# A change to a kernel

A Trainium2 kernel in raw Bass. Each change is traced through the code before it is run; then its result is given, and at the end why.

## The inputs

From the reference program:

~~~python
kernel_name = 'mk_seq_preln_d4_jaxref_r8_3aa8cc'
~~~

The reference program's inputs, by name, type and shape:

~~~text
L0_attn_x: float32 [2, 1024, 128]
L0_attn_gamma_in: float32 [128]
L0_attn_Wq: float32 [128, 1024]
L0_attn_Wk: float32 [128, 1024]
L0_attn_Wv: float32 [128, 1024]
L0_attn_gnn_w: float32 [2, 64, 64]
L0_attn_gnn_b: float32 [2, 64]
L0_attn_lin_w: float32 [64, 64]
L0_attn_lin_b: float32 [64]
L0_attn_Wo: float32 [1024, 128]
L0_attn_gamma_out: float32 [128]
L0_ffn_W1: float32 [128, 512]
L0_ffn_b1: float32 [512]
L0_ffn_quantum_phases: float32 [512]
L0_ffn_quantum_weights_real: float32 [512]
L0_ffn_quantum_weights_imag: float32 [512]
L0_ffn_W2: float32 [512, 128]
L0_ffn_b2: float32 [128]
L1_attn_w_qkv: float32 [192, 128]
L1_attn_w_out: float32 [128, 64]
L1_attn_b_out: float32 [128]
L1_ffn_Wg: float32 [128, 8]
L1_ffn_bg: float32 [8]
L1_ffn_W1: float32 [8, 128, 128]
L1_ffn_b1: float32 [8, 128]
L1_ffn_W2: float32 [8, 128, 128]
L1_ffn_b2: float32 [8, 128]
L2_attn_wg_w: float32 [128, 128]
L2_attn_wg_b: float32 [128]
L2_attn_wq_w: float32 [128, 128]
L2_attn_wq_b: float32 [128]
L2_attn_wk_w: float32 [128, 128]
L2_attn_wk_b: float32 [128]
L2_attn_wv_w: float32 [128, 128]
L2_attn_wv_b: float32 [128]
L2_attn_out_w: float32 [128, 128]
L2_attn_out_b: float32 [128]
L2_ffn_router_w: float32 [8, 128]
L2_ffn_wg: float32 [8, 128, 512]
L2_ffn_wu: float32 [8, 128, 512]
L2_ffn_wd: float32 [8, 512, 128]
L3_attn_W_in: float32 [128, 512]
L3_attn_conv_w: float32 [256, 4]
L3_attn_conv_b: float32 [256]
L3_attn_W_x: float32 [256, 40]
L3_attn_W_dt: float32 [8, 256]
L3_attn_b_dt: float32 [256]
L3_attn_A_log: float32 [256, 16]
L3_attn_D: float32 [256]
L3_attn_W_out: float32 [256, 128]
L3_ffn_gate_w: float32 [8, 128]
L3_ffn_gate_b: float32 [8]
L3_ffn_expert_bias: float32 [8]
L3_ffn_w1: float32 [8, 128, 512]
L3_ffn_b1: float32 [8, 512]
L3_ffn_w2: float32 [8, 512, 128]
L3_ffn_b2: float32 [8, 128]
~~~

## The kernel

This version passes the check below. Parts that the changes do not touch are left out, as marked.

~~~python
from contextlib import ExitStack
import concourse.bass as bass
from concourse import mybir
ALU = mybir.AluOpType
ACT = mybir.ActivationFunctionType
F32 = mybir.dt.float32
F32R = mybir.dt.float32r
BF16 = mybir.dt.bfloat16
I32 = mybir.dt.int32
AX_X = mybir.AxisListType.X
P = 128
NB = 2
SEQ = 1024
TOK = NB * SEQ
# ... lines 15 to 18 left out
    def __init__(self, sem, start=0):
        self.sem = sem
# ... lines 21 to 24 left out
    def then_wait(self, eng, ins):
        self.mark(ins)
        eng.wait_ge(self.sem, self.n)
# ... lines 28 to 30 left out
def spread(ap, shape):
    return ap.unsqueeze(len(ap.shape)).broadcast_to(shape)
def ln_stats(dve, step, work, src, tiles, waits=None):
    st, mv, ve = work["stats"], work["mv"], work["ve"]
# ... lines 35 to 43 left out
def ln_rstd(dve, step, work, tiles):
    ve, sd, y, z = work["ve"], work["sd"], work["rstd"], work["newton"]
# ... lines 46 to 62 left out
    def sb(n, shape, dt=F32):
        return ctx.enter_context(nc.sbuf_tensor(f"{name}_{n}", shape, dt))
    def pb(n, shape, dt=F32):
        return ctx.enter_context(nc.psum_tensor(f"{name}_{n}", shape, dt))
    def sem(n):
        used.append(nc.alloc_semaphore(f"{name}_{n}"))
        return used[-1]
    return sb, pb, sem
def prenorm(nc, name, x, xnT, ident, rounds=1, gamma=None, xn_keep=None, loads=(), gate=None):
    with ExitStack() as ctx:
        sb, pb, sem = scope(nc, ctx, name)
        xn = xn_keep if xn_keep is not None else sb("xn", [P, TT, P])
        work = ln_work(sb, name, TT)
        bank = [pb(f"turned{n}", [P, 4, P]) for n in range(4)]
        step_done, ve_ready, root_ready = sem("step"), sem("ve_ready"), sem("root_ready")
# ... lines 78 to 85 left out
        def _(dve):
            step = Count(step_done)
            src = x
            for r in range(rounds):
                ln_stats(dve, step, work, src, TT).then_inc(ve_ready, 1)
                dve.wait_ge(root_ready, r + 1)
                ln_rstd(dve, step, work, TT)
                for t in range(TT):
                    ins = dve.tensor_scalar(xn[:, t, :], src[:, t, :], work["mv"][:, t, 0:1],
                                            work["rstd"][:, t:t + 1], ALU.subtract, ALU.mult)
# ... lines 96 to 102 left out
        def _(act):
            for r in range(rounds):
                act.wait_ge(ve_ready, r + 1)
                act.activation(work["sd"][:, :], work["ve"][:, :], ACT.Sqrt).then_inc(root_ready, 1)
            for g in range(4):
                act.wait_ge(turned_ready, g + 1)
                act.activation(xnT[:, g * 512:(g + 1) * 512], bank[g][:, :, :].rearrange("p a b -> p (a b)"),
                               ACT.Copy, scale=1.0 if gamma is None else gamma).then_inc(kept, 1)
# ... lines 111 to 130 left out
def l0_attention(nc, d, x, xnT, ident, const):
    with ExitStack() as ctx:
        sb, pb, sem = scope(nc, ctx, "l0a")
# ... lines 134 to 157 left out
        S = sb("S", [P, ST * 2, DH])
# ... lines 159 to 169 left out
        work = ln_work(sb, "l0o", ST)
# ... lines 171 to 197 left out
        def half(t, c):
# ... lines 199 to 219 left out
        def _(sp):
            for dst, src in ((maskf, d["cmask"]), (wo, d["wo"]), (go, d["gout"].partition_broadcast(P)),
                             (gnnb[0], d["gnn_row"][0:1, :].partition_broadcast(P)),
                             (gnnb[1], d["gnn_row"][1:2, :].partition_broadcast(P))):
# ... lines 224 to 237 left out
            def load(rows):
                sp.dma_start(wp[:, 0:3 * P], d["wqkv"][rows, :]).then_inc(w_in, 16)
                sp.dma_start(wvT[:, :], d["wvT"][rows, :]).then_inc(w_in, 16)
            def weights(rows, u):
                sp.wait_ge(vw_ready, u * 2)
                load(rows)
# ... lines 244 to 254 left out
        def _(pool):
# ... lines 256 to 269 left out
            def body(g, prev, nb):
# ... lines 271 to 285 left out
                for c in range(2):
                    pool.tensor_tensor(heads8(T, c), VW[:, 4 * c:4 * c + 4, :].rearrange("p a (h w) -> p (a h) w", w=DH),
                                       spread(small[:, 3, 8 * c:8 * c + 8], [P, 8, DH]), ALU.mult).then_inc(t1a_done, 1)
# ... lines 289 to 291 left out
                for c in range(2):
                    pool.wait_ge(gelu1_done, g * 2 + (c + 1))
                    t = slice(4 * c, 4 * c + 4)
                    pool.tensor_tensor(heads8(G, c), F1[:, t, :].rearrange("p a (h w) -> p (a h) w", w=DH),
                                       spread(small[:, 2, 8 * c:8 * c + 8], [P, 8, DH]), ALU.mult).then_inc(own_done, 1)
# ... lines 297 to 304 left out
        def _(act):
            def keep_hi(src, dst, ready, kept, scale, u):
                act.wait_ge(ready, u + 1)
                for h in range(2):
                    act.activation(dst[0:DH, h, :], src[h * DH:(h + 1) * DH, :], ACT.Copy, scale=scale).then_inc(kept, 1)
            def keep_comp(u):
                act.wait_ge(comp_ready, u + 1)
                act.activation(wp[:, 3 * P:4 * P], turn[:, 0:P], ACT.Copy).then_inc(comp_kept, 1)
            def keep_v(u):
                for c in range(2):
# ... lines 315 to 318 left out
                    act.activation(VH[:, t, :], v[:, :, 0:P], ACT.Copy).then_inc(v_kept, 1)
                    act.activation(VW[:, t, :], v[:, :, P:2 * P], ACT.Copy).then_inc(vw_kept, 1)
            def keep_mrows(u):
                for h in range(2):
                    act.wait_ge(mrow_ready, u * 2 + (h + 1))
                    act.activation(Q2[DH:W65, h, :], ring[h][0:1, :], ACT.Copy, scale=-1.0).then_inc(mrow_kept, 1)
# ... lines 325 to 330 left out
            def keep_ft(n, c):
                act.wait_ge(fturned, n * 2 - (1 - c))
                act.activation(half(FT, c), turn[:, :], ACT.Copy).then_inc(ft_kept, 1)
# ... lines 334 to 337 left out
            def body(g, prev, nb):
                for n in range(2 * ST):
# ... lines 340 to 348 left out
                    if n == 13:
                        act.wait_ge(agg1_ready, g * 2 + 1)
                        act.activation(half(UT, 0), agg[0][:, :], ACT.Copy).then_inc(ut_kept, 1)
# ... lines 352 to 357 left out
                act.activation(half(UT, 1), agg[1][:, :], ACT.Copy).then_inc(ut_kept, 1)
# ... lines 359 to 365 left out
                for c in range(2):
# ... lines 367 to 369 left out
                    act.activation(half(UT, c), agg[c][:, :], ACT.Copy).then_inc(u2_kept, 1)
# ... lines 371 to 376 left out
            def last(b):
                act.wait_ge(ve_ready, b + 1)
                act.activation(work["sd"][:, :], work["ve"][:, :], ACT.Sqrt).then_inc(root_ready, 1)
            for_units(act, first, body, tail, last)
        @block.tensor
        def _(pe):
# ... lines 383 to 388 left out
            def project(dst, part, b, ready):
                for c in range(2):
                    mm = pe.matmul(half(dst, c), wp[:, part * P:(part + 1) * P],
# ... lines 392 to 402 left out
            def row_scores(u, *which):
                for n in which:
# ... lines 405 to 408 left out
                    elif n == 1:
# ... lines 410 to 516 left out
            def mix(n, c):
# ... lines 518 to 526 left out
                mm = pe.matmul(prod[:, :], lin[:, :], half(FT, c), start=False, stop=True, skip_group_check=True)
# ... lines 528 to 538 left out
            def body(g, prev, nb):
                for jt in range(ST):
# ... lines 541 to 543 left out
                    if prev is not None:
                        if jt == 0:
                            turn_f(g, 0)
                        elif jt == 1:
                            mix(g, 0)
                        elif jt == 2:
                            turn_f(g, 1)
                        elif jt == 3:
                            mix(g, 1)
                    elif jt == 0:
# ... lines 554 to 615 left out
        def _(dve):
# ... lines 617 to 661 left out
            def scaled(g, c, ready, done):
                dve.wait_ge(ready, g * 2 + (c + 1))
                dve.tensor_tensor(heads8(S, c), as_heads(prod), spread(small[:, 0, 8 * c:8 * c + 8], [P, 8, DH]),
                                  ALU.mult).then_inc(done, 1)
            def out1(g, c):
                scaled(g, c, p1_ready, s1a_done)
                dve.wait_ge(uturned, g * 2 + (c + 1))
                dve.tensor_tensor(heads8(AO, c), as_heads(turn), spread(small[:, 1, 8 * c:8 * c + 8], [P, 8, DH]),
# ... lines 670 to 713 left out
            def last(b):
# ... lines 715 to 721 left out
                ln_stats(dve, step, work, Y, ST).then_inc(ve_ready, 1)
                dve.wait_ge(root_ready, b + 1)
                ln_rstd(dve, step, work, ST)
                for it in range(ST):
                    step.mark(dve.tensor_scalar(Y[:, it, :], Y[:, it, :], work["mv"][:, it, 0:1],
                                                  work["rstd"][:, it:it + 1], ALU.subtract, ALU.mult))
# ... lines 728 to 743 left out
def l0_ffn(nc, d, x, xnT):
    F = d["f0_w1"].shape[1]
    FC = F // P
    with ExitStack() as ctx:
        sb, pb, sem = scope(nc, ctx, "l0f")
# ... lines 749 to 755 left out
        outp = [pb(f"outp{n}", [P, 4, P]) for n in range(2)]
# ... lines 757 to 763 left out
        def _(sp):
            for dst, src in ((w1, d["f0_w1"]), (vec, d["f0_vec"]), (w2, d["f0_w2"]), (b2, d["f0_b2"].partition_broadcast(P))):
# ... lines 766 to 800 left out
        def _(dve):
# ... lines 802 to 823 left out
            def add(g):
# ... lines 825 to 827 left out
                dve.tensor_tensor(s, outp[g % 2][:, :, :], s, ALU.add).then_inc(out_kept, 1)
# ... lines 829 to 837 left out
        def _(pe):
            pe.wait_ge(w_in, 64)
            def down(g):
                if g >= 2:
                    pe.wait_ge(out_kept, g - 1)
                for c in range(FC):
                    pe.wait_ge(act_ready, FC * g + c + 1)
                    for t in range(4):
                        mm = pe.matmul(outp[g % 2][:, t, :], a[:, g % 2, c, t * P:(t + 1) * P], w2[:, c, :],
# ... lines 847 to 856 left out
def l1_attention(nc, d, x, xnT, ident):
    DI = d["a1_out"].shape[0]
    scale = DI ** -0.5
    with ExitStack() as ctx:
        sb, pb, sem = scope(nc, ctx, "l1a")
# ... lines 862 to 886 left out
        def _(sp):
            for dst, src in ((wqkv[:, :], d["a1_qkv"]), (maskf[:, :], d["cmask"]), (wout[0:DI, :], d["a1_out"]),
                             (wout[DI:2 * DI, :], d["a1_out"]), (bout[:, :], d["a1_bout"].partition_broadcast(P))):
# ... lines 890 to 906 left out
        def _(act):
            for b in range(2):
                act.wait_ge(q_ready, b + 1)
                act.activation(qa[0:DI, b, :], ring[b][0:DI, :], ACT.Copy, scale=scale).then_inc(q_kept, 1)
            for b in range(2):
                act.wait_ge(mrow_ready, b + 1)
                act.activation(qa[DI:DI + 1, b, :], ring[b][0:1, :], ACT.Copy, scale=-1.0).then_inc(mrow_kept, 1)
# ... lines 914 to 918 left out
            for it in range(ST):
                act.wait_ge(at_ready, it + 1)
                act.activation(AT[:, it, :], agg[2 + it % 2][:, 0:P], ACT.Copy).then_inc(at_kept, 1)
# ... lines 922 to 1007 left out
        def _(dve):
# ... lines 1009 to 1031 left out
            for it in range(ST):
# ... lines 1033 to 1035 left out
                dve.tensor_tensor(AO[:, it, :, :], a[:, :, 0:DI], spread(rs[:, it, :], [P, 2, DI]), ALU.mult).then_inc(ao_ready, 1)
# ... lines 1037 to 1042 left out
def first_best(dve, step, pick, score, best, rank, prio, shape):
    step.then_wait(dve, dve.tensor_reduce(best, score, AX_X, ALU.max))
    step.then_wait(dve, dve.tensor_tensor(rank, score, spread(best, shape), ALU.is_ge))
    step.then_wait(dve, dve.tensor_tensor(rank, rank, prio, ALU.mult))
    step.then_wait(dve, dve.tensor_reduce(best, rank, AX_X, ALU.max))
    step.then_wait(dve, dve.tensor_tensor(pick, rank, spread(best, shape), ALU.is_equal))
def gate_top1(nc, name, d, keys, x, ident, pick, norm):
    wkey, bkeys, b2key = keys
    with ExitStack() as ctx:
        sb, pb, sem = scope(nc, ctx, name)
# ... lines 1053 to 1058 left out
        loads = [(wg, d[wkey]), (b2, d[b2key]), (prio, d["prio"].partition_broadcast(P))]
        norm(loads + [(t, d[k].partition_broadcast(P)) for t, k in zip(bias, bkeys)], (wg, lg))
# ... lines 1061 to 1081 left out
        def _(act):
            for g in range(4):
                act.wait_ge(pt_ready, g + 1)
                act.activation(pickT[:, 4 * g:4 * g + 4, :], pt[g % 2][:, :, :], ACT.Copy).then_inc(pt_kept, 1)
# ... lines 1086 to 1101 left out
def experts_dense(nc, name, kind, d, keys, x, xnT, cw):
# ... lines 1103 to 1106 left out
    with ExitStack() as ctx:
        sb, pb, sem = scope(nc, ctx, name)
# ... lines 1109 to 1114 left out
        outp = [pb(f"outp{n}", [P, 4, P]) for n in range(2)]
# ... lines 1116 to 1119 left out
        func = {"gelu": ACT.Gelu, "relu": ACT.Relu, "silu": ACT.Silu}[kind]
# ... lines 1121 to 1148 left out
        def _(pe):
            def body(i, j):
# ... lines 1151 to 1159 left out
                def downf(g):
                    m = 4 * j + g
                    wait(pe, out_added, i * 8 + m - 1)
                    for c in range(FC):
                        pe.wait_ge(act_ready, i * 8 * FC + m * FC + c + 1)
                        for t in range(4):
                            mm = pe.matmul(outp[g % 2][:, t, :], a[:, g % 2, c, t * P:(t + 1) * P], down[j][:, c, :],
# ... lines 1167 to 1188 left out
        def _(dve):
            def body(i, j):
# ... lines 1191 to 1200 left out
                def downf(g):
                    m = 4 * j + g
                    dve.wait_ge(out_ready, i * 8 + m + 1)
                    for t in range(4):
                        s = x[:, 4 * g + t, :]
                        w = cw[:, 4 * g + t, :][:, bass.ds(i * 2 + j, 1)]
                        ins = dve.scalar_tensor_tensor(s, outp[g % 2][:, t, :], w, s, ALU.mult, ALU.add)
# ... lines 1208 to 1210 left out
def l2_attention(nc, d, x, xnT, ident):
    NH = 16
    W = 3 * P + 1
    with ExitStack() as ctx:
        sb, pb, sem = scope(nc, ctx, "l2a")
# ... lines 1216 to 1220 left out
        QT, qroom = sb("QT", [P, TOK]), sb("qroom", [P, TOK])
# ... lines 1222 to 1227 left out
        outp = [pb(f"outp{n}", [P, 4, P]) for n in range(2)]
# ... lines 1229 to 1237 left out
        def _(sp):
            for dst, src in ((wkgv, d["a2_wkgv"]), (bkgv, d["a2_bkgv"].partition_broadcast(P)), (wq, d["a2_wq"]),
                             (bq, d["a2_bq"]), (heads, d["heads"]), (wo, d["a2_wo"]), (bo, d["a2_bo"].partition_broadcast(P))):
# ... lines 1241 to 1248 left out
        def _(pe):
# ... lines 1250 to 1275 left out
            def project(g):
# ... lines 1277 to 1279 left out
                for t in range(4):
                    mm = pe.matmul(outp[g % 2][:, t, :], OT[:, 4 * g + t, :], wo[:, :], start=True, stop=True)
# ... lines 1282 to 1301 left out
        def _(act):
# ... lines 1303 to 1313 left out
            for g in range(4):
                act.wait_ge(ot_ready, g + 1)
                act.activation(OT[:, 4 * g:4 * g + 4, :], qp[g % 2][:, :].rearrange("p (t w) -> p t w", t=4),
                               ACT.Copy).then_inc(ot_kept, 1)
        @block.vector
        def _(dve):
# ... lines 1320 to 1343 left out
            def add(g):
                dve.wait_ge(out_ready, g + 1)
                s = x[:, 4 * g:4 * g + 4, :]
                dve.tensor_tensor(s, outp[g % 2][:, :, :], s, ALU.add).then_inc(out_added, 1)
            dve.wait_ge(bo_added, 1)
            for n in range(TT // 2):
# ... lines 1350 to 1354 left out
                for t in range(2):
                    ins = dve.tensor_tensor(O[:, 2 * n + t, :].rearrange("p (h w) -> p h w", h=NH),
                                            ps[:, t, 0:P].rearrange("p (h w) -> p h w", h=NH),
                                            spread(z[:, 2 * n + t, :], [P, NH, P // NH]), ALU.mult)
# ... lines 1359 to 1365 left out
CAP = int(1.25 * TOK / NE)
SLOTS = NE * CAP
SJ = SLOTS // P
ROW = P + 2
YROWS = 2 * TOK + SLOTS
BITS = 12
BIG = 1 << BITS
def l2_moe(nc, d, x, xnT, ident, norm):
    with ExitStack() as ctx:
        sb, pb, sem = scope(nc, ctx, "moe")
# ... lines 1376 to 1379 left out
        slots = nc.dram_tensor("moe_slots", (SLOTS + 2 * TOK, ROW), F32, kind="Internal").ap()
        Y = nc.dram_tensor("moe_Y", (YROWS, P), F32, kind="Internal").ap()
        w_in, slots_set, y_set = sem("w_in"), sem("slots_set"), sem("y_set")
        with ExitStack() as early:
# ... lines 1384 to 1387 left out
            norm(XR[0][:, :, 0:P], [(wr, d["f2_router"]), (prio, d["prio"].partition_broadcast(P)), (digits, d["digits"]),
# ... lines 1389 to 1391 left out
def route_slots(nc, d, ident, lg, prio, digits, same, pickrow, XR, XS, idx, W, slots, Y, w_in, slots_set, y_set):
    R = P // NE
    DIGITS = 8
    with ExitStack() as ctx:
        sb, pb, sem = scope(nc, ctx, "rt")
# ... lines 1397 to 1401 left out
        WR, keep, cum = (sb(n, [P, TOK]) for n in ("WR", "keep", "cum"))
        zeros = sb("zeros", [P, TOK])
# ... lines 1404 to 1423 left out
        def _(sp):
# ... lines 1425 to 1428 left out
            for k in range(2):
                y = Y[k * TOK:(k + 1) * TOK, :].rearrange("(p r) w -> p (r w)", p=P)
                sp.dma_start(y, zeros[:, :]).then_inc(y_set, 16)
            sp.wait_ge(blank_ready, 1)
            rows = slots[0:SLOTS, :].rearrange("(j p) w -> p j w", p=P)
            sp.dma_start(rows, XS[:, :, :]).then_inc(slots_set, 16)
# ... lines 1435 to 1437 left out
        def _(pool):
# ... lines 1439 to 1449 left out
            for k in range(2):
                pool.tensor_scalar(XR[k][:, :, P + 1], tokid[:, :], float(k * TOK), None, ALU.add).then_inc(ids_made, 1)
            pool.iota(XS[:, :, P + 1], pattern=[[P, SJ]], base=2 * TOK, channel_multiplier=1,
# ... lines 1453 to 1456 left out
        def _(pe):
# ... lines 1458 to 1467 left out
            for half in range(2):
                pe.wait_ge(pk_ready, half + 1)
                for t in range(half * TT // 2, (half + 1) * TT // 2):
                    mm = pe.matmul(pp[:, t, :], cum[:, t * P:(t + 1) * P], pickrow[:, :], start=True, stop=True)
            mm = pe.transpose(lastp, cum[:, TOK - 1:TOK].broadcast_to([P, P]), ident[:, :])
            mm.then_inc(pp_ready, 1)
        @block.scalar
        def _(act):
            act.wait_ge(exp_in, 1)
            act.activation(prob[:, :, :], prob[:, :, :], ACT.Exp).then_inc(exp_done, 1)
            for g in range(4):
                act.wait_ge(wt_ready, g + 1)
                act.activation(WR[:, g * 512:(g + 1) * 512], wt[g][:, :], ACT.Copy).then_inc(wr_kept, 1)
        @block.vector
        def _(dve):
# ... lines 1483 to 1488 left out
            dve.tensor_tensor(prob[:, :, :], lg[:, :, :], spread(best[:, :], shape), ALU.subtract).then_inc(exp_in, 1)
# ... lines 1490 to 1492 left out
            step.then_wait(dve, dve.tensor_tensor(prob[:, :, :], prob[:, :, :], spread(tot[:, :], shape), ALU.mult))
# ... lines 1494 to 1501 left out
            step.then_wait(dve, dve.tensor_tensor(prob[:, :, :], prob[:, :, :], spread(tot[:, :], shape), ALU.mult))
            dve.tensor_copy(wide[:, :, :].rearrange("p t (e r) -> p (t e) r", r=R),
                            spread(prob[:, :, :].rearrange("p t e -> p (t e)"), [P, TT * NE, R])).then_inc(wide_ready, 1)
            dve.wait_ge(wr_kept, 4)
            dve.wait_ge(pool_step, 6)
            for k in range(DIGITS):
# ... lines 1508 to 1514 left out
                elif k == 1:
                    for c in range(2):
                        step.mark(dve.tensor_reduce(XR[c][:, :, P], kept2[:, c, :, :], AX_X, ALU.add))
                elif k == 2:
                    step.mark(dve.tensor_tensor(prod2[:, :, :, :], picks[:, :, :, :],
                                                base[:, :].unsqueeze(1).unsqueeze(1).broadcast_to(both), ALU.mult))
                elif k == 3:
# ... lines 1522 to 1530 left out
            half = TOK // 2
            dve.tensor_tensor_scan(cum[:, 0:half], keep[:, 0:half], zeros[:, 0:half], 0.0, ALU.add, ALU.add).then_inc(pk_ready, 1)
            dve.wait_ge(pk_ready, 1)
            dve.tensor_tensor_scan(cum[:, half:TOK], keep[:, half:TOK], zeros[:, half:TOK], cum[:, half - 1:half],
# ... lines 1535 to 1562 left out
def expert_slots(nc, x, ident, XR, XS, idx, W, slots, Y, w_in, slots_set, y_set):
    FC = 4
    with ExitStack() as ctx:
        sb, pb, sem = scope(nc, ctx, "e2")
# ... lines 1567 to 1573 left out
        outp = [pb(f"outp{n}", [P, 4, P]) for n in range(4)]
# ... lines 1575 to 1597 left out
        def _(sp):
            sp.wait_ge(put, 16 * 2 * TT)
            for g in range(SJ // 4):
                rows = slots[g * 512:(g + 1) * 512, :].rearrange("(j p) w -> p j w", p=P)
                sp.dma_start(XS[:, 4 * g:4 * g + 4, :], rows).then_inc(rows_in[g], 16)
            sp.wait_ge(sent, 16 * SJ)
            for g in range(4):
                for k in range(2):
                    y = Y[k * TOK + g * 512:k * TOK + (g + 1) * 512, :].rearrange("(t p) w -> p t w", p=P)
                    sp.dma_start(back[:, k, 4 * g:4 * g + 4, :], y).then_inc(back_in[g], 16)
        @block.tensor
        def _(pe):
            for g in range(SJ // 4):
# ... lines 1611 to 1613 left out
                for t in range(4):
                    mm = pe.transpose(outp[g % 4][:, t, :], XS[:, 4 * g + t, 0:P], ident[:, :])
# ... lines 1616 to 1626 left out
            def down(e):
                pe.wait_ge(act_ready, (e + 1) * FC)
                for j, s0, s1 in tiles_of(e):
# ... lines 1630 to 1632 left out
                    for c in range(FC):
                        mm = pe.matmul(outp[j % 4][r, 0, :], a[:, e % 2, c, s0 - e * CAP:s1 - e * CAP],
# ... lines 1635 to 1646 left out
        def _(act):
            for g in range(SJ // 4):
                act.wait_ge(turned, g + 1)
                act.activation(XT[:, g * 512:(g + 1) * 512], outp[g % 4][:, :, :].rearrange("p a b -> p (a b)"),
                               ACT.Copy).then_inc(turn_kept, 1)
# ... lines 1652 to 1656 left out
        def _(dve):
# ... lines 1658 to 1671 left out
            def weigh(e):
                for j in range(SJ):
                    if done_by[j] == e:
                        dve.wait_ge(out_ready, j + 1)
                        dve.tensor_scalar(eo[:, j, :], outp[j % 4][:, 0, :], XS[:, j, P:P + 1], None, ALU.mult).then_inc(out_kept, 1)
            for e in range(NE):
                mult(e)
                if e:
                    weigh(e - 1)
            weigh(NE - 1)
# ... lines 1682 to 1688 left out
TJ = (TOK + NE * (P - 1)) // P
F3 = 4
def l3_moe(nc, d, x, xnT, ident, out, norm):
    with ExitStack() as ctx:
        sb, pb, sem = scope(nc, ctx, "me3")
# ... lines 1694 to 1701 left out
        slots = nc.dram_tensor("me3_slots", (TJ * P, ROW), F32, kind="Internal").ap()
        Y = nc.dram_tensor("me3_Y", (TOK + TJ * P, P), F32, kind="Internal").ap()
        w1_in, w2_in, slots_set = sem("w1_in"), sem("w2_in"), sem("slots_set")
        with ExitStack() as early:
# ... lines 1706 to 1710 left out
            norm(XR[:, :, 0:P], [(wg, d["f3_wg"]), (prio, d["prio"].partition_broadcast(P)), (before, d["before"]),
                                 (bias[0], d["f3_bg"].partition_broadcast(P)), (bias[1], d["f3_be"].partition_broadcast(P)),
# ... lines 1713 to 1715 left out
def gate_slots(nc, d, lg, prio, before, bias, b1, XR, XS, idx, eid, pick, b1t, W1, W2, slots, w1_in, w2_in, slots_set):
    with ExitStack() as ctx:
        sb, pb, sem = scope(nc, ctx, "g3")
# ... lines 1719 to 1723 left out
        tileno, after, eidf = sb("tileno", [P, TJ]), sb("after", [P, TJ, NE]), sb("eidf", [P, TJ])
# ... lines 1725 to 1741 left out
        def _(pool):
            step = Count(pool_step)
            step.then_wait(pool, pool.memset(XS[:, :, :], 0.0))
            pool.iota(XS[:, :, P + 1], pattern=[[P, TJ]], base=TOK, channel_multiplier=1,
# ... lines 1746 to 1771 left out
        def _(act):
            act.wait_ge(bt_ready, 1)
            act.activation(b1t[:, :, :], bt[:, :, :], ACT.Copy).then_inc(bt_kept, 1)
# ... lines 1775 to 1817 left out
def expert_tiles(nc, x, ident, XR, XS, idx, eid, pick, b1t, W1, W2, b2, slots, Y, w1_in, w2_in, out):
    GROUPS = [(j, min(j + 4, TJ)) for j in range(0, TJ, 4)]
    NG = len(GROUPS)
    with ExitStack() as ctx:
        sb, pb, sem = scope(nc, ctx, "e3")
# ... lines 1823 to 1829 left out
        bank = [pb(f"bank{n}", [P, 4, P]) for n in range(4)]
        hid = [pb(f"hid{n}", [P, F3, P]) for n in range(2)]
        outp = [pb(f"outp{n}", [P, P]) for n in range(2)]
# ... lines 1833 to 1850 left out
        def _(sp):
            sp.wait_ge(put, 16 * TT)
            for g, (j0, j1) in enumerate(GROUPS):
                rows = slots[j0 * P:j1 * P, :].rearrange("(j p) w -> p j w", p=P)
                sp.dma_start(XS[:, j0:j1, :], rows).then_inc(rows_in[g], 16)
# ... lines 1856 to 1864 left out
        def _(pe):
# ... lines 1866 to 1895 left out
            def down(j):
# ... lines 1897 to 1900 left out
                for c in range(F3):
                    mm = pe.matmul(outp[j % 2][:, :], a[:, j % 2, c, :], W2[:, bass.ds(which[j] * 512 + c * P, P)],
# ... lines 1903 to 1910 left out
        def _(act):
            for g in range(4):
                act.wait_ge(pt_ready, g + 1)
                act.activation(pickT[:, 4 * g:4 * g + 4, :], bank[g % 2][0:NE, :, :], ACT.Copy).then_inc(pt_kept, 1)
            for g, (j0, j1) in enumerate(GROUPS):
                act.wait_ge(turned, g + 1)
                act.activation(XT[:, j0 * P:j1 * P], bank[g % 4][:, 0:j1 - j0, :].rearrange("p a b -> p (a b)"),
                               ACT.Copy).then_inc(turn_kept, 1)
# ... lines 1919 to 1926 left out
        def _(dve):
# ... lines 1928 to 1942 left out
            def keep_out(j):
                dve.wait_ge(out_ready, j + 1)
                dve.tensor_copy(eo[:, j, :], outp[j % 2][:, :]).then_inc(out_kept, 1)
# ... lines 1946 to 1961 left out
def l3_mixer(nc, d, x, xnT, ident):
    DI = d["m_conv"].shape[0]
    HALF = DI // P
    NS = d["m_alog"].shape[1]
    RK = d["m_wdt"].shape[0]
    KC = d["m_conv"].shape[1]
    PAD = KC - 1
    with ExitStack() as ctx:
        sb, pb, sem = scope(nc, ctx, "mx")
        win = sb("win", [P, 2 * DI])
        conv, convb = sb("conv", [P, HALF, KC]), sb("convb", [P, HALF])
        wdt8, wbc = sb("wdt8", [P, HALF, RK]), sb("wbc", [P, HALF, 2 * NS])
        wdt = sb("wdt", [RK, DI])
# ... lines 1975 to 2002 stand in the diff
        out_ready, out_added, bc_ready, ysum_ready = sem("out_ready"), sem("out_added"), sem("bc_ready"), sem("ysum_ready")
        block = ctx.enter_context(nc.Block(no_gpsimd_drain=True))
        loads = ((win, "m_win"), (conv, "m_conv3"), (convb, "m_convb"), (wdt8, "m_wx_dt"), (wbc, "m_wx_bc"), (wdt, "m_wdt"),
                 (bdt, "m_bdt"), (A, "m_alog3"), (Dp, "m_D"), (wout, "m_wout"), (sel1, "sel32"))
        NW = 16 * len(loads)
        du = XI
        def du_of(h, b):
            return du[:, h, b, 0:SEQ]
        @block.sync
# ... lines 2012 to 2017 stand in the diff
            items = [(p, h, b) for p in range(2) for h in range(HALF) for b in range(NB)]
            for n, (p, h, b) in enumerate(items):
                if n >= 4:
                    pe.wait_ge(proj_kept, n - 3)
                for c in range(2):
                    mm = pe.matmul(work[n % 4][:, c * 512:(c + 1) * 512], win[:, p * DI + h * P:p * DI + (h + 1) * P],
                                   xnT[:, b * SEQ + c * 512:b * SEQ + (c + 1) * 512], start=True, stop=True)
                mm.then_inc(proj_ready, 1)
            for b in range(NB):
                pe.wait_ge(proj_kept, 8)
                pe.wait_ge(xc_ready, HALF * NB)
                for m, (wt, rows) in enumerate(((wbc, 2 * NS), (wdt8, RK))):
                    for c in range(2):
                        for h in range(HALF):
                            mm = pe.matmul(work[2 * b + m][0:rows, c * 512:(c + 1) * 512], wt[:, h, :],
                                           XC[:, h, b * SEQ + c * 512:b * SEQ + (c + 1) * 512],
                                           start=(h == 0), stop=(h == HALF - 1))
                    mm.then_inc(dbl_ready, 1)
# ... lines 2036 to 2041 stand in the diff
                mm.then_inc(step_ready, 1)
            pe.wait_ge(bc_ready, 1)
            pe.wait_ge(v_kept, 4)
            def rows(out, r, b, ready):
                for c in range(2):
                    mm = pe.matmul(out[:, c * 512:(c + 1) * 512], sel[:, r, :],
                                   bc[:, b * SEQ + c * 512:b * SEQ + (c + 1) * 512], start=True, stop=True)
                mm.then_inc(ready, 1)
            def hc_waited(k):
                if on_pool[k]:
                    pe.wait_ge(hc_pool, pooled[k] + 1)
                else:
# ... lines 2054 to 2083 stand in the diff
                pe.wait_ge(ysum_ready, HALF * (b + 1))
                for g in range(2):
                    for t in range(4):
                        for h in range(HALF):
                            tok = b * SEQ + (4 * g + t) * P
                            mm = pe.matmul(outp[b][:, g * 512 + t * P:g * 512 + (t + 1) * P], XC[:, h, tok:tok + P], wout[:, h, :],
                                           start=(h == 0), stop=(h == HALF - 1))
                    mm.then_inc(out_ready, 1)
        @block.scalar
        def _(act):
            act.wait_ge(w_in, NW)
            items = [(p, h, b) for p in range(2) for h in range(HALF) for b in range(NB)]
            for n, (p, h, b) in enumerate(items):
                act.wait_ge(proj_ready, n + 1)
                if p == 0:
                    act.wait_ge(pads, 1)
                    act.activation(XI[:, h, b, PAD:PAD + SEQ], work[n % 4][:, :], ACT.Copy).then_inc(proj_kept, 1)
                else:
                    act.activation(SZ[:, h, b * SEQ:(b + 1) * SEQ], work[n % 4][:, :], ACT.Silu).then_inc(proj_kept, 1)
            for n, (h, b) in enumerate((h, b) for h in range(HALF) for b in range(NB)):
                s = XC[:, h, b * SEQ:(b + 1) * SEQ]
                act.wait_ge(conv_ready, n + 1)
                act.activation(s, s, ACT.Silu, bias=convb[:, h:h + 1]).then_inc(xc_ready, 1)
# ... lines 2107 to 2112 stand in the diff
                    act.wait_ge(dt_ready, h)
                for b in range(NB):
                    act.wait_ge(step_ready, NB * h + b + 1)
                    act.activation(Ex[:, b * SEQ:(b + 1) * SEQ], work[NB * h + b][:, :], ACT.Abs,
                                   bias=bdt[:, h:h + 1]).then_inc(abs_ready, 1)
                    act.activation(V[:, b * SEQ:(b + 1) * SEQ], work[NB * h + b][:, :], ACT.Identity,
                                   bias=bdt[:, h:h + 1]).then_inc(v_kept, 1)
                act.wait_ge(abs_ready, NB * (h + 1))
                act.activation(Ex[:, :], Ex[:, :], ACT.Exp, scale=-1.0).then_inc(e_ready, 1)
                act.wait_ge(u_ready, h + 1)
# ... lines 2123 to 2146 stand in the diff
        @block.gpsimd
        def _(pool):
            pool.memset(XI[:, :, :, 0:PAD], 0.0).then_inc(pads, 1)
            pool.wait_ge(du_ready, HALF * NB)
# ... lines 2151 to 2179 stand in the diff
                step.then_wait(dve, dve.tensor_scalar(s, XI[:, h, b, 0:SEQ], conv[:, h, 0:1], None, ALU.mult))
                for k in range(1, KC):
                    ins = dve.scalar_tensor_tensor(s, XI[:, h, b, k:k + SEQ], conv[:, h, k:k + 1], s, ALU.mult, ALU.add)
                    if k < KC - 1:
                        step.then_wait(dve, ins)
                ins.then_inc(conv_ready, 1)
            for b in range(NB):
                c = slice(b * SEQ, (b + 1) * SEQ)
                dve.wait_ge(dbl_ready, 2 * b + 1)
                dve.tensor_copy(rest[:, c], work[2 * b][0:32, :]).then_inc(rest_kept, 1)
            dve.wait_ge(rest_kept, NB)
# ... lines 2191 to 2204 left out
            for h in range(HALF):
# ... lines 2206 to 2209 left out
                step.then_wait(dve, dve.tensor_scalar(hst[:, 0:2, :].rearrange("p a b -> p (a b)"), Ex[:, :], 1.0, 1.0, ALU.add, ALU.subtract))
                step.then_wait(dve, dve.tensor_tensor(Ex[:, :], Ex[:, :], hst[:, 0:2, :].rearrange("p a b -> p (a b)"), ALU.subtract))
                step.then_wait(dve, dve.scalar_tensor_tensor(Ex[:, :], V[:, :], 0.0, Ex[:, :], ALU.max, ALU.add))
                dve.wait_ge(ln_ready, h + 1)
                dve.tensor_tensor(DT[:, h, :], DT[:, h, :], Ex[:, :], ALU.add).then_inc(dt_ready, 1)
            dve.wait_ge(dt_ready, HALF)
            dve.wait_ge(xc_ready, HALF * NB)
            for h in range(HALF):
# ... lines 2218 to 2247 stand in the diff
                    s = x[:, b * ST + 4 * g:b * ST + 4 * g + 4, :]
                    dve.tensor_tensor(s, outp[b][:, g * 512:(g + 1) * 512].rearrange("p (t w) -> p t w", t=4), s,
                                      ALU.add).then_inc(y_ready, 1)
def more_layouts(a, out):
    import numpy as np
    def chunks(w):
        return w.reshape(-1, P, w.shape[-1]).transpose(1, 0, 2)
# ... lines 2255 to 2301 left out
def program(nc, d, out, upto=99, start=0):
    with ExitStack() as ctx:
        sb, pb, sem = scope(nc, ctx, "main")
        x = sb("x", [P, TT, P])
        xnT = sb("xnT", [P, TOK])
        ident = sb("ident", [P, P])
# ... lines 2308 to 2353 left out
def kernel(**inputs):
# ... lines 2355 to 2359 left out
    d = {n: nc.dram_tensor(f"in_{n}", v.shape, mybir.dt.from_np(v.dtype), kind="ExternalInput").ap()
         for n, v in arrays.items()}
    out = nc.dram_tensor("out_x", (P, TT, P), F32, kind="ExternalOutput").ap()
# ... lines 2363 to 2366 left out
~~~

## The check

Each version is built for the chip and then run in the instruction-level simulator with its race detector on. The run must end, and the outputs must be finite and agree with the reference within bounds. A version can fail by a data race, a semaphore race, a deadlock, NaN or inf, wrong values, a read of memory that it has not written, or a refusal by the build. The simulator fills memory that was never written with NaN and refuses most reads of bytes that still belong to an earlier tile.

## Change 1, to the kernel above

~~~diff
--- before.py
+++ after.py
@@ -1975,28 +1975,35 @@
         bdt, A, Dp = sb("bdt", [P, HALF]), sb("A", [P, HALF, NS]), sb("Dp", [P, HALF])
         wout = sb("wout", [P, HALF, P])
         sel1 = sb("sel1", [96, 2 * NS])
-        sel = sb("sel", [96, 2 * NS, P], BF16)
+        sel = sb("sel", [96, NS, P], BF16)
+        brow = sb("brow", [32, TOK])
         XI = sb("XI", [P, HALF, NB, PAD + SEQ])
         XC, SZ, DT = (sb(n, [P, HALF, TOK]) for n in ("XC", "SZ", "DT"))
         V, Ex = sb("V", [P, TOK]), sb("Ex", [P, TOK])
         dt8 = sb("dt8", [RK, TOK])
         bc, rest = sb("bc", [96, TOK], BF16), sb("rest", [32, TOK])
-        dBu, hst = sb("dBu", [P, 3, SEQ]), sb("hst", [P, 3, SEQ])
+        DEEP = 4
+        dBu, hst = sb("dBu", [P, DEEP, SEQ]), sb("hst", [P, DEEP, SEQ])
         BB, CC = sb("BB", [P, 3, SEQ]), sb("CC", [P, 2, SEQ])
-        Bp, Cp = pb("Bp", [P, SEQ]), pb("Cp", [P, SEQ])
-        dA, ysum = pb("dA", [P, SEQ]), pb("ysum", [P, SEQ])
-        work = [Bp, Cp, ysum, dA]
-        outp = [Bp, Cp]
+        brows = nc.dram_tensor("mx_brows", (NS, TOK), F32, kind="Internal").ap()
+        Cp, dA = pb("Cp", [P, SEQ]), pb("dA", [P, SEQ])
+        ysum = [pb(f"ysum{h}", [P, SEQ]) for h in range(HALF)]
+        work = [ysum[0], Cp, ysum[1], dA]
+        outp = [dA, Cp]
         SECTIONS = NB * HALF
         PIECES = SECTIONS * NS
-        on_pool = [k % NS in (1, 4, 6, 9, 11, 14) for k in range(PIECES)]
+        ROWS = NB * NS
+        def piece(k):
+            return k // HALF // NS, k // HALF % NS, k % HALF
+        on_pool = [k % HALF == 1 and k // HALF % 4 != 3 for k in range(PIECES)]
         pooled = [sum(on_pool[:k]) for k in range(PIECES + 1)]
         w_in, pads, proj_ready, proj_kept = sem("w_in"), sem("pads"), sem("proj_ready"), sem("proj_kept")
         tap_done, conv_ready, xc_ready = sem("tap_done"), sem("conv_ready"), sem("xc_ready")
         dbl_ready, dbl_kept, step_ready, v_kept = sem("dbl_ready"), sem("dbl_kept"), sem("step_ready"), sem("v_kept")
         abs_ready, e_ready, u_ready, ln_ready, dt_ready = (sem(n) for n in ("abs_ready", "e_ready", "u_ready", "ln_ready", "dt_ready"))
         a_exp, a_ready, du_ready, dve_step = sem("a_exp"), sem("a_ready"), sem("du_ready"), sem("dve_step")
-        b_ready, b_kept, c_ready, dA_ready, dBu_ready = (sem(n) for n in ("b_ready", "b_kept", "c_ready", "dA_ready", "dBu_ready"))
+        c_ready, dA_ready, dBu_ready = (sem(n) for n in ("c_ready", "dA_ready", "dBu_ready"))
+        brow_kept, brows_out, b_in = sem("brow_kept"), sem("brows_out"), [sem(f"b_in{j}") for j in range(3)]
         scanned, summed, y_ready = sem("scanned"), sem("summed"), sem("y_ready")
         hc_dve, hc_pool, c_kept = sem("hc_dve"), sem("hc_pool"), sem("c_kept")
         rest_kept, ysum_read = sem("rest_kept"), sem("ysum_read")
@@ -2012,6 +2019,14 @@
         def _(sp):
             for dst, k in loads:
                 sp.dma_start(dst[:], d[k]).then_inc(w_in, 16)
+            sp.wait_ge(brow_kept, NB)
+            sp.dma_start(brows, brow[0:NS, :]).then_inc(brows_out, 16)
+            sp.wait_ge(brows_out, 16)
+            for q in range(ROWS):
+                if q >= 3:
+                    sp.wait_ge(dBu_ready, HALF * (q - 2))
+                b, n = q // NS, q % NS
+                sp.dma_start(BB[:, q % 3, :], brows[n:n + 1, b * SEQ:(b + 1) * SEQ].partition_broadcast(P)).then_inc(b_in[q % 3], 16)
         @block.tensor
         def _(pe):
             pe.wait_ge(w_in, NW)
@@ -2036,6 +2051,7 @@
             for n, (h, b) in enumerate((h, b) for h in range(HALF) for b in range(NB)):
                 pe.wait_ge(dbl_kept, NB)
                 pe.wait_ge(rest_kept, NB)
+                pe.wait_ge(brow_kept, NB)
                 for c in range(2):
                     mm = pe.matmul(work[n][:, c * 512:(c + 1) * 512], wdt[:, h * P:(h + 1) * P],
                                    dt8[:, b * SEQ + c * 512:b * SEQ + (c + 1) * 512], start=True, stop=True)
@@ -2054,30 +2070,25 @@
                     pe.wait_ge(hc_dve, k + 1 - pooled[k])
             def state_sum(k):
                 hc_waited(k)
-                m, n = k // NS, k % NS
-                if n == 0 and m:
-                    pe.wait_ge(ysum_read, m)
+                b, n, h = piece(k)
+                if n == 0 and b:
+                    pe.wait_ge(ysum_read, HALF * (b - 1) + h + 1)
                 for c in range(2):
-                    mm = pe.matmul(ysum[:, c * 512:(c + 1) * 512], ident[:, :], hst[:, k % 3, c * 512:(c + 1) * 512],
+                    mm = pe.matmul(ysum[h][:, c * 512:(c + 1) * 512], ident[:, :], hst[:, k % DEEP, c * 512:(c + 1) * 512],
                                    start=(n == 0), stop=(n == NS - 1), skip_group_check=True)
                 mm.then_inc(summed, 1)
-            def row_b(k):
-                if k >= 1:
-                    pe.wait_ge(b_kept, k)
-                rows(Bp, k % NS, k // NS // HALF, b_ready)
-            def row_c(k):
-                if k >= 1 and on_pool[k - 1]:
+            def row_c(q):
+                k = HALF * q
+                if q:
+                    pe.wait_ge(hc_dve, k - pooled[k])
                     pe.wait_ge(c_kept, pooled[k])
-                elif k >= 1:
-                    pe.wait_ge(hc_dve, k - pooled[k])
-                rows(Cp, k % NS + NS, k // NS // HALF, c_ready)
-            row_b(0)
+                rows(Cp, q % NS, q // NS, c_ready)
+            row_c(0)
             for k in range(PIECES):
-                if k + 1 < PIECES:
-                    row_b(k + 1)
-                row_c(k)
                 if k >= 2:
                     state_sum(k - 2)
+                if k % HALF == HALF - 1 and k + 1 < PIECES:
+                    row_c(k // HALF + 1)
             state_sum(PIECES - 2)
             state_sum(PIECES - 1)
             for b in range(NB):
@@ -2107,6 +2118,8 @@
             for b in range(NB):
                 act.wait_ge(dbl_ready, 2 * b + 2)
                 act.activation(dt8[:, b * SEQ:(b + 1) * SEQ], work[2 * b + 1][0:RK, :], ACT.Copy).then_inc(dbl_kept, 1)
+                act.wait_ge(rest_kept, b + 1)
+                act.activation(brow[:, b * SEQ:(b + 1) * SEQ], work[2 * b][0:32, :], ACT.Copy).then_inc(brow_kept, 1)
             act.activation(A[:, :, :], A[:, :, :], ACT.Exp).then_inc(a_exp, 1)
             for h in range(HALF):
                 if h:
@@ -2123,24 +2136,15 @@
                 act.activation(DT[:, h, :], DT[:, h, :], ACT.Ln).then_inc(ln_ready, 1)
             act.wait_ge(a_ready, 1)
             act.wait_ge(dt_ready, HALF)
-            def keep_b(k):
-                act.wait_ge(b_ready, k + 1)
-                if k >= 3:
-                    act.wait_ge(dBu_ready, k - 2)
-                act.activation(BB[:, k % 3, :], Bp[:, :], ACT.Copy).then_inc(b_kept, 1)
-            keep_b(0)
             for k in range(PIECES):
-                m, n = k // NS, k % NS
-                b, h = m // HALF, m % HALF
+                b, n, h = piece(k)
                 for c in range(2):
                     if k >= 1:
                         act.wait_ge(scanned, 2 * (k - 1) + c + 1)
                     act.activation(dA[:, c * 512:(c + 1) * 512], DT[:, h, b * SEQ + c * 512:b * SEQ + (c + 1) * 512],
                                    ACT.Exp, scale=A[:, h, n:n + 1]).then_inc(dA_ready, 1)
-                if k + 1 < PIECES:
-                    keep_b(k + 1)
                 if on_pool[k]:
-                    act.wait_ge(c_ready, k + 1)
+                    act.wait_ge(c_ready, k // HALF + 1)
                     if pooled[k] >= 2:
                         act.wait_ge(hc_pool, pooled[k] - 1)
                     act.activation(CC[:, pooled[k] % 2, :], Cp[:, :], ACT.Copy).then_inc(c_kept, 1)
@@ -2151,29 +2155,33 @@
             def weigh(k):
                 pool.wait_ge(c_kept, pooled[k] + 1)
                 pool.wait_ge(scanned, 2 * k + 2)
-                pool.tensor_tensor(hst[:, k % 3, :], hst[:, k % 3, :], CC[:, pooled[k] % 2, :], ALU.mult).then_inc(hc_pool, 1)
-            def finish(m):
-                b, h = m // HALF, m % HALF
+                pool.tensor_tensor(hst[:, k % DEEP, :], hst[:, k % DEEP, :], CC[:, pooled[k] % 2, :], ALU.mult).then_inc(hc_pool, 1)
+            def finish(b, h):
                 s = XC[:, h, b * SEQ:(b + 1) * SEQ]
-                pool.wait_ge(ysum_read, m + 1)
+                pool.wait_ge(ysum_read, HALF * b + h + 1)
                 pool.tensor_tensor(s, s, SZ[:, h, b * SEQ:(b + 1) * SEQ], ALU.mult).then_inc(ysum_ready, 1)
             for k in range(PIECES):
-                m, n = k // NS, k % NS
-                pool.wait_ge(b_kept, k + 1)
-                if k >= 3:
-                    pool.wait_ge(scanned, 2 * (k - 3) + 2)
-                pool.tensor_tensor(dBu[:, k % 3, :], du_of(m % HALF, m // HALF), BB[:, k % 3, :], ALU.mult).then_inc(dBu_ready, 1)
-                if k >= 1 and on_pool[k - 1]:
-                    weigh(k - 1)
-                if n == 3 and m:
-                    finish(m - 1)
-            finish(SECTIONS - 1)
+                b, n, h = piece(k)
+                q = k // HALF
+                pool.wait_ge(b_in[q % 3], 16 * (q // 3 + 1))
+                if k >= DEEP:
+                    pool.wait_ge(scanned, 2 * (k - DEEP) + 2)
+                pool.tensor_tensor(dBu[:, k % DEEP, :], du_of(h, b), BB[:, q % 3, :], ALU.mult).then_inc(dBu_ready, 1)
+                if k >= 2 and on_pool[k - 2]:
+                    weigh(k - 2)
+                if n == 3 and b:
+                    finish(b - 1, h)
+            for k in (PIECES - 2, PIECES - 1):
+                if on_pool[k]:
+                    weigh(k)
+            for h in range(HALF):
+                finish(NB - 1, h)
         @block.vector
         def _(dve):
             step = Count(dve_step)
             dve.wait_ge(w_in, NW)
             dve.wait_ge(pads, 1)
-            step.then_wait(dve, dve.tensor_copy(sel[:, :, :], spread(sel1[:, :], [96, 2 * NS, P])))
+            step.then_wait(dve, dve.tensor_copy(sel[:, :, :], spread(sel1[:, NS:2 * NS], [96, NS, P])))
             for n, (h, b) in enumerate((h, b) for h in range(HALF) for b in range(NB)):
                 dve.wait_ge(proj_kept, n + 1)
                 s = XC[:, h, b * SEQ:(b + 1) * SEQ]
@@ -2218,30 +2226,30 @@
                 for b in range(NB):
                     c = slice(b * SEQ, (b + 1) * SEQ)
                     dve.tensor_tensor(du_of(h, b), DT[:, h, c], XC[:, h, c], ALU.mult).then_inc(du_ready, 1)
-            def finish(m):
-                b, h = m // HALF, m % HALF
+            def finish(b, h):
                 s = XC[:, h, b * SEQ:(b + 1) * SEQ]
-                dve.wait_ge(summed, NS * (m + 1))
-                dve.scalar_tensor_tensor(s, s, Dp[:, h:h + 1], ysum[:, :], ALU.mult, ALU.add).then_inc(ysum_read, 1)
+                dve.wait_ge(summed, HALF * (NS * (b + 1) - 1) + h + 1)
+                dve.scalar_tensor_tensor(s, s, Dp[:, h:h + 1], ysum[h][:, :], ALU.mult, ALU.add).then_inc(ysum_read, 1)
             for k in range(PIECES):
-                m, n = k // NS, k % NS
-                if k >= 3:
-                    dve.wait_ge(summed, k - 2)
+                b, n, h = piece(k)
+                if k >= DEEP:
+                    dve.wait_ge(summed, k - DEEP + 1)
                 dve.wait_ge(dBu_ready, k + 1)
                 for c in range(2):
                     half = slice(c * 512, (c + 1) * 512)
                     dve.wait_ge(dA_ready, k * 2 + (c + 1))
                     if c:
                         dve.wait_ge(scanned, k * 2 + 1)
-                    dve.tensor_tensor_scan(hst[:, k % 3, half], dA[:, half], dBu[:, k % 3, half],
-                                           hst[:, k % 3, 511:512] if c else 0.0, ALU.mult, ALU.add).then_inc(scanned, 1)
-                if n == 2 and m:
-                    finish(m - 1)
+                    dve.tensor_tensor_scan(hst[:, k % DEEP, half], dA[:, half], dBu[:, k % DEEP, half],
+                                           hst[:, k % DEEP, 511:512] if c else 0.0, ALU.mult, ALU.add).then_inc(scanned, 1)
+                if n == 1 and b:
+                    finish(b - 1, h)
                 if not on_pool[k]:
-                    dve.wait_ge(c_ready, k + 1)
+                    dve.wait_ge(c_ready, k // HALF + 1)
                     dve.wait_ge(scanned, k * 2 + 2)
-                    dve.tensor_tensor(hst[:, k % 3, :], hst[:, k % 3, :], Cp[:, :], ALU.mult).then_inc(hc_dve, 1)
-            finish(SECTIONS - 1)
+                    dve.tensor_tensor(hst[:, k % DEEP, :], hst[:, k % DEEP, :], Cp[:, :], ALU.mult).then_inc(hc_dve, 1)
+            for h in range(HALF):
+                finish(NB - 1, h)
             for b in range(NB):
                 for g in range(2):
                     dve.wait_ge(out_ready, NB * b + g + 1)
~~~

### Trace

**Step 1. Hunks in order.**
- Buffers: `sel` halves to NS rows; `brow` [32, TOK] is new; `dBu` and `hst` go to DEEP = 4 slots; `brows` is a new DRAM tensor.
- PSUM: `Bp` goes, `ysum` becomes two tensors; `work = [ysum[0], Cp, ysum[1], dA]`, `outp = [dA, Cp]`.
- Order and semaphores: pieces now run b, n, h; `on_pool` is new; `b_ready` and `b_kept` go; `brow_kept`, `brows_out` and `b_in[3]` come.
- sp: stores `brow`, then loads broadcast B rows into `BB`.
- PE: waits on `brow_kept`; `row_b` goes; `row_c(q)` runs once per pair of pieces.
- ACT: copies `brow`; `keep_b` goes; the `Cp` to `CC` copy waits on `c_ready` at `k // HALF + 1`.
- Pool: new `b_in` waits; `weigh` lags by two; `finish(b, h)`.
- DVE: `sel` comes from the second half of `sel1`; slots modulo DEEP; `finish` and `c_ready` counts change.

**Step 2. Sizes.** `work[NB * h + b]` has four entries with NB = 2, so HALF = 2. The old `on_pool` list reaches 14 and `work[2 * b][0:32, :]` holds 2·NS rows, so NS = 16, PIECES = 64, ROWS = 32. PSUM is four tensors of 4 KiB, 16 KiB per partition, exactly the eight banks, as before. SBUF changes by −4 (`sel`) +8 (`brow`) +8 (`dBu`, `hst`), so +12 KiB. The printed mixer tensors with `x`, `xnT` and `ident` come to about 186 KiB. That is under the usable space, though the full total includes unprinted tensors.

**Step 3. B rows through DRAM.** Who writes `brow` before its store? ACT does, from `work[2 * b][0:32, :]`, after `dbl_ready` ≥ 2b+2 and `rest_kept` ≥ b+1. The second wait puts the DVE copy to `rest` before the ACT read of the same banks. PE overwrites `work` only after `brow_kept` ≥ NB. sp waits `brow_kept` ≥ 2, stores rows 0 to 15, waits `brows_out` ≥ 16, then loads. The DMA page of the Trainium skill says a dependent DMA needs the earlier one's full completion count; that wait is present. Values: the old `row_b` used rows 0 to 15, so these are B.

**Step 4. `BB` slots.** q = 0, 1, 2 load at once. For q = 3, `dBu_ready` ≥ 2 means pieces 0 and 1 have used slot 0. For q = 31, ≥ 58 means pieces 56 and 57, which are q = 28, slot 1. Pool waits `b_in[0]` ≥ 16 for q = 0, ≥ 32 for q = 3, and `b_in[1]` ≥ 176 for q = 31. Only one load per slot semaphore is in flight, so no count is ambiguous. Lines 2191 to 2204 are left out, so whether they use `BB` as scratch cannot be seen; the printed lines do not.

**Step 5. C selector.** `sel1[:, NS:2 * NS]` has 16 columns, spread to [96, 16, P]. `rows(Cp, q % NS, q // NS, c_ready)` then picks C row n for batch b. This matches the old `k % NS + NS`.

**Step 6. `hst`, `dBu`, `CC` slots.** At k = 4 DVE waits `summed` ≥ 1, so `state_sum(0)` has read slot 0. At k = 63 it is ≥ 60, which is piece 59, slot 3. Pool's `dBu` at k = 4 waits `scanned` ≥ 2, both scans of piece 0. `CC` alternates under `hc_pool` ≥ `pooled[k] - 1`. All close.

**Step 7. Could the engines wait in a circle?** `row_c(q)` is issued at PE trip 2q−1 after `state_sum(2q-3)`. That needs Pool `weigh(2q-3)`, in Pool trip 2q−1 behind `dBu(2q-1)`, which needs only scans of piece 2q−5. At the batch turn, `state_sum(32)` needs `ysum_read` ≥ 1, given at DVE trip 34 by `finish(0, 0)`. That needs `summed` ≥ 31, piece 30, summed at PE trip 32. Trip 35 needs 32, piece 31, PE trip 33. `row_c(17)` comes at PE trip 33, before that wait. Every wait points backwards.

**Step 8. Reuse of `Cp` by PE.** `row_c(1)` waits `hc_dve` ≥ 2 − 1 = 1 and `c_kept` ≥ 1, covering DVE's piece 0 and ACT's copy for piece 1. `row_c(4)`: k = 8, `pooled[8]` = 3, so `hc_dve` ≥ 5 and `c_kept` ≥ 3. PE is ordered after both readers.

**Step 9. Are the two readers of `Cp` ordered against each other?** Formerly one row served one piece, so one engine read it. Now row q serves piece 2q on DVE and, when q % 4 is not 3, piece 2q+1 through ACT.
- DVE, k = 0: after `scanned` ≥ 2 it runs `dve.tensor_tensor(hst[:, k % DEEP, :], hst[:, k % DEEP, :], Cp[:, :], ALU.mult)`, reading both banks.
- ACT, k = 1: `dA` half 0 waits `scanned` ≥ 1, half 1 waits `scanned` ≥ 2. Then `act.wait_ge(c_ready, k // HALF + 1)` is c_ready ≥ 1, already met by row 0, and `pooled[1]` = 0 skips the `hc_pool` wait. It copies `Cp[:, :]` into `CC`.

Nothing in ACT waits on `hc_dve`, and DVE does not wait on `c_kept`. Both start from the same event, the second scan of piece 0. ACT has one 512-column Exp first, near 0.6 µs; DVE's multiply streams 1024 fp32 columns at one per cycle, over 1 µs. The copy begins while the multiply still reads. The middle trip k = 33 is alike: `c_ready` ≥ 17, `hc_pool` ≥ `pooled[33] - 1` = 11, an older Pool multiply, no `hc_dve`.

**Step 10. Does read against read count?** The PSUM page of the Trainium skill says ScalarE and VectorE reads of one bank and quadrant at once raise the collision error, reads against reads included, with mostly wrong data. Both accesses cover all partitions and both banks of `Cp`. The added `rest_kept` wait in Step 3 serialises exactly such a pair, and no matching line exists here.

**Step 11. Tail.** `outp[0]` is `dA`. PE reaches it after `state_sum(63)`; piece 63 is on DVE, so `hc_dve` follows the last scan and the last `Cp` read. The final `finish` waits 63 and 64 and reads `ysum`, separate banks. `ysum_ready` counts 2 and 4 match.

**Step 12. Weighing.** Slots, counts, the DRAM trip and progress close. The fault expected is the unordered pair on `Cp` at pieces 0 and 1, repeated for most pairs: a PSUM bank conflict between ACT and DVE. The remaining doubt is whether the detector reports two reads. The forecast is a data race.

Verdict before the run: it fails with a data race (chance of passing: 30 in 100).

### Result

The version failed with a data race.

~~~text
PsumBankConflict: PSUM bank conflict (core 0): Activation READ(mx_Cp) and the earlier DVE READ(mx_Cp) both use PSUM bank 0, partitions 0-31, and nothing orders them: the earlier instruction is DVE instruction #1975 and engine Activation is only synchronized with DVE instructions through #1974.
Prior Instruction I-10354 : DVE TensorTensor wait:S[mx_scanned]>=2 out=[dt.float32@mx_hst_set:[[4096, 128], [1, 1024]]] in=[dt.float32@mx_hst_set:[[4096, 128], [1, 1024]], dt.float32@mx_Cp_set:[[1024, 128], [1, 1024]]] op=AluOpType.mult  update:S[mx_hc_dve]++1
Current Instruction I-9659 : ACT Activation wait:S[mx_c_ready]>=1 out=[dt.float32@mx_CC_set:[[2048, 128], [1, 1024]]] in=[dt.float32@mx_Cp_set:[[1024, 128], [1, 1024]], 0, 1, 0] func=ActivationFunctionType.Copy  update:S[mx_c_kept]++1
~~~

## Trying a fix

Step 9 found this pair: I-10354 is DVE's piece 0 multiply from `mx_Cp`, I-9659 ACT's piece 1 copy. ACT is synchronized through #1974, one short of multiply #1975. Before copying, ACT must wait for `hc_dve` of piece k-1, count `k - pooled[k]`.

~~~diff
--- before.py
+++ after.py
@@ -2146,4 +2146,5 @@
                 if on_pool[k]:
                     act.wait_ge(c_ready, k // HALF + 1)
+                    act.wait_ge(hc_dve, k - pooled[k])
                     if pooled[k] >= 2:
                         act.wait_ge(hc_pool, pooled[k] - 1)
~~~

Piece k-1 is even, so DVE always multiplies it; the count is 1 at k = 1 and 33 - 12 = 21 at k = 33. The next DVE read of `Cp` follows `row_c`, which waits on `c_kept`. ACT has issued piece k's `dA` before the wait, and DVE's multiply needs nothing later, so no circle appears. The remaining risk is a hidden fault, such as left-out scratch use of `BB`. Chance of passing: 88 in 100.

The patched version passed the check.

The run confirms that ordering ACT's copy behind DVE's multiply clears the conflict and that no further fault shows; the patched version was not run on a chip. The patch cures the fault. It gives up the overlap of those two reads, which is the collision itself, and no part of the change. The opposite order, a DVE wait on `c_kept` before the even piece's multiply, is another place.

## Why change 1 failed

The rule that decides the case is that reads count against reads: by the Trainium skill's PSUM page, ScalarE and VectorE reads of one bank and quadrant at once raise `PSUM_COLLISION`, mostly with wrong data. A chip would be harmed if the reads overlap, which the latency figures make likely (not run).

In the passing kernel each `row_c(k)` served one piece, so one engine read that row.

The trace in hindsight. The forecast was right, by the right cause. Steps 9 and 10 decided it, and both hold: Step 9 compared the two readers with each other, and Step 10 supplied the rule that reads count.

Step 7 is wrong in one word: `dBu(2q-1)` does not need "only" the scans of piece 2q−5, since Pool also waits on `b_in` in that trip. Besides `brow_kept` and `brows_out`, met before the loads begin, that load waits only for older `dBu_ready` counts, so the step's conclusion stands.

The doubt in Step 12 over two reads is settled. Step 2's unprinted total and Step 4's unseen use of `BB` rested on left-out lines; the failing run reached past the build, and the patched version's pass covers the rest in the simulator.

To carry over. When one PSUM tile written once starts to serve two pieces that different engines consume, check that its two readers are ordered against each other, and not only against the writer: on trn2 a ScalarE read and a VectorE read of one bank and quadrant at the same time collide, even on different columns.
